# A change to a kernel

A Trainium2 kernel in raw Bass. Each change is traced through the code before it is run; then its result is given, and at the end why.

## The inputs

From the reference program:

~~~python
kernel_name = 'mk_prb_d1_jaxref_r4_b561d4'
_drawn_inputs = setup_inputs
def setup_inputs(seed: int=0):
    np.random.seed(seed)
    _w = jnp.asarray
    def _L0_attn_setup():
        import jax, jax.numpy as jnp
        import numpy as np
        D_MODEL = 512
        NUM_HEADS = 16
        DK = D_MODEL // NUM_HEADS
        key = jax.random.key(seed)
        kx, kq, kk, kv, ko = jax.random.split(key, 5)
        s = 1.0 / np.sqrt(D_MODEL)
        return {'x': jax.random.normal(kx, (4, 512, D_MODEL), dtype=jnp.float32), 'Wq': jax.random.normal(kq, (D_MODEL, D_MODEL), dtype=jnp.float32) * s, 'Wk': jax.random.normal(kk, (D_MODEL, D_MODEL), dtype=jnp.float32) * s, 'Wv': jax.random.normal(kv, (D_MODEL, D_MODEL), dtype=jnp.float32) * s, 'Wo': jax.random.normal(ko, (D_MODEL, D_MODEL), dtype=jnp.float32) * s}
    _L0_attn_in = _L0_attn_setup()
    def _L0_ffn_setup():
        import jax, jax.numpy as jnp
        import numpy as np
        B, S, H, I = (1, 64, 512, 1536)
        def _quantized_matmul(x, w, scale):
            wq = w.astype(jnp.float8_e4m3fn).astype(x.dtype)
            y = jnp.einsum('bsi,io->bso', x, wq)
            return y * scale
        key = jax.random.key(seed)
        ks = jax.random.split(key, 7)
        return {'x': jax.random.normal(ks[0], (B, S, H), dtype=jnp.float32), 'gate_w': jax.random.normal(ks[1], (H, I), dtype=jnp.float32) * 0.02, 'up_w': jax.random.normal(ks[2], (H, I), dtype=jnp.float32) * 0.02, 'down_w': jax.random.normal(ks[3], (I, H), dtype=jnp.float32) * 0.02, 'gate_scale': jax.random.uniform(ks[4], (I,), dtype=jnp.float32, minval=0.5, maxval=1.5), 'up_scale': jax.random.uniform(ks[5], (I,), dtype=jnp.float32, minval=0.5, maxval=1.5), 'down_scale': jax.random.uniform(ks[6], (H,), dtype=jnp.float32, minval=0.5, maxval=1.5)}
    _L0_ffn_in = _L0_ffn_setup()
    _d = {'L0_attn_x': _L0_attn_in['x'], 'L0_attn_Wq': _L0_attn_in['Wq'], 'L0_attn_Wk': _L0_attn_in['Wk'], 'L0_attn_Wv': _L0_attn_in['Wv'], 'L0_attn_Wo': _L0_attn_in['Wo'], 'L0_ffn_gate_w': _L0_ffn_in['gate_w'], 'L0_ffn_up_w': _L0_ffn_in['up_w'], 'L0_ffn_down_w': _L0_ffn_in['down_w'], 'L0_ffn_gate_scale': _L0_ffn_in['gate_scale'], 'L0_ffn_up_scale': _L0_ffn_in['up_scale'], 'L0_ffn_down_scale': _L0_ffn_in['down_scale']}
    _x0 = _d['L0_attn_x']
    _d['L0_attn_x'] = jax.random.normal(jax.random.fold_in(jax.random.key(seed), 1), (4, 1024, 512), dtype=_x0.dtype)
    del _x0
    return _d
def setup_inputs(seed=0):
    import zlib
    import numpy as np
    out = dict(_drawn_inputs(seed))
    spreads = {}
    factors = {}
    for name, (base, spread) in spreads.items():
        noise = np.random.default_rng([zlib.crc32(name.encode()), seed]).standard_normal(out[name].shape)
        drawn = base * np.exp(spread * noise) if base else spread * noise
        out[name] = jnp.asarray(drawn.astype(out[name].dtype))
    for name, factor in factors.items():
        out[name] = (out[name] * factor).astype(out[name].dtype)
    return out
~~~

## The kernel

This version passes the check below. Parts that the changes do not touch are left out, as marked.

~~~python
from contextlib import ExitStack
import concourse.bass as bass
from concourse import mybir
F32 = mybir.dt.float32
F16 = mybir.dt.float16
BF16 = mybir.dt.bfloat16
I32 = mybir.dt.int32
U32 = mybir.dt.uint32
ALU = mybir.AluOpType
ACT = mybir.ActivationFunctionType
AX = mybir.AxisListType
ds = bass.ds
P = 128
B, S, D = 4, 1024, 512
H, DK = 16, 32
# ... lines 16 to 18 left out
NH = B * H
# ... lines 20 to 22 left out
QB = S // P
VE = 2 * DK + 2
VN = 2 * DK + 1
# ... lines 26 to 36 left out
NIT = NH // HEADS_PER_IT
LAG = S // (2 * P)
# ... lines 39 to 54 left out
MB = 6
MQ = MB * P
# ... lines 57 to 72 left out
            at += w
U = 9
STEPS = HEADS_PER_IT * U
POOL_LOW = (1, 2, 4)
DVE_LOW = tuple(u for u in range(NE) if u not in POOL_LOW)
RING = 5
FU = 2
FP = FC // 2
E_STEP = {0: 0, 1: 1, 2: 2, 6: 3, 7: 4, 8: 5}
HIGH_STEP = {1: 0, 2: 1, 3: 2, 7: 3, 8: 4, 9: 5}
LOW_STEP = {2: 0, 3: 1, 4: 2, 8: 3, 9: 4, 10: 5}
ROW_SCORES_STEP = {1: 0, 3: 1}
ROW_MAX_STEP = {1: 0, 3: 1}
ROW_EXP_STEP = {2: 0, 5: 1}
ROW_HIGH_STEP = {3: 0, 6: 1}
ROW_LOW_STEP = {4: 0, 7: 1}
def low_parts(units, k):
    return len(units) * (k // NE) + sum(u <= k % NE for u in units)
# ... lines 91 to 97 stand in the diff
ADD_DOWN_STEP = {5: 0, 14: 1}
GATE_STEP = {4: 0, 6: 1, 8: 2, 14: 3, 16: 4, 18: 5, 22: 6, 23: 7, 25: 8, 27: 9, 31: 10, 33: 11}
UP_STEP = {5: 0, 7: 1, 13: 2, 15: 3, 17: 4, 18: 5, 22: 6, 24: 7, 26: 8, 27: 9, 31: 10, 34: 11}
TANH_STEP = {k + 1: f for k, f in UP_STEP.items()}
SWIGLU_STEP = {k + 2: f for k, f in UP_STEP.items()}
FUSE_STEP = {**{k + 3: f // 2 for k, f in UP_STEP.items() if f > 1 and f % 2 == 1}, 15: 0}
SPLIT_STEP = {12: 0, 20: 1}
PROJ_STEP = {19: [(0, 0)], 20: [(0, 1)], 21: [(0, 2)], 28: [(1, 0)], 29: [(1, 1)], 30: [(1, 2)]}
PROJ_PIECES = 3
NLATE = 4
ADD_OUT_STEP = {22: 0, 31: 1}
def at_step(table, it, k):
    found = [(table[k], it)] if k in table else []
    if k + STEPS in table and it > 0:
        found.append((table[k + STEPS], it - 1))
    return found
def of_head(table, n, u):
    found = [(table[u], n)] if u in table else []
# ... lines 116 to 118 left out
def wait(eng, sem, value):
    if value > 0:
        eng.wait_ge(sem, value)
class Rows:
    pass
def load_head(sp, rows, n, i):
    for dst, dram, parts in ((rows.q_st[i], rows.q_dram, (HI, LO, HI)), (rows.k_st[i], rows.k_dram, (HI, HI, LO))):
        for r, w in enumerate(parts):
            sp.dma_start(dst[r * DK:(r + 1) * DK, :], dram[w, ds(n, 1)].rearrange("a d t -> (a d) t")
# ... lines 128 to 131 left out
def store_row(sp, rows, i, m):
    sp.wait_ge(rows.mt_copied, m)
    sp.dma_start(rows.q_st[i][3 * DK:3 * DK + 2, 0:MQ], rows.m_row[i % 2][:, :]).then_inc(rows.row_loaded[i], 16)
def maxima_scores(nc, pe, rows, banks, m, i, units):
    part = slice(0, 3 * DK)
    for u in units:
        blk, k0, w = M_UNITS[u]
        wait(pe, rows.m_red, NM * m + u + 1 - len(banks))
        nc.tensor.matmul(banks[u % len(banks)][:, 0:w], rows.q_st[i][part, blk * P:(blk + 1) * P],
                         rows.k_st[i][part, k0:k0 + w], start=True, stop=True).then_inc(rows.m_mm, 1)
def row_maxima(nc, dve, rows, banks, m, par, units):
    mx = rows.mx[par]
    for u in units:
# ... lines 145 to 148 left out
        if len(banks) > 2:
            wait(dve, rows.m_red, NM * m + u - 1)
        src = banks[u % len(banks)][:, 0:w]
        at = mx[:, i:i + 1]
        if k0 + w == (i + 1) * P:
            if k0:
                dve.wait_ge(rows.m_red, NM * m + M_UNITS.index((i, 0, 512)) + 1)
            dve.wait_ge(rows.m_mm, NM * m + u + 1)
            ins = nc.vector.tensor_tensor_reduce(
                out=rows.junk[u % 2][:, 0:w], in0=src, in1=rows.mask[:, 512 - w:512], scale=1.0,
                scalar=at if k0 else MASKED, op0=ALU.add, op1=ALU.max, accum_out=at)
        else:
            dve.wait_ge(rows.m_mm, NM * m + u + 1)
            ins = nc.vector.tensor_reduce(at, src, AX.X, ALU.max)
        ins.then_inc(rows.m_red, 1)
def high_maxima(nc, act, rows, m, par):
    act.wait_ge(rows.m_red, NM * (m + 1))
    wait(act, rows.mt_mm, m)
    nc.scalar.mul(rows.m_part[:, 0:MB], rows.mx[par][:, :], -1.0 / MSCALE).then_inc(rows.m_hi, 1)
def low_maxima(nc, pool, rows, m, par):
    pool.wait_ge(rows.m_red, NM * (m + 1))
    nc.gpsimd.tensor_scalar(rows.m_neg[:, :], rows.mx[par][:, :], -1.0 / MSCALE, None, ALU.mult).then_inc(rows.m_neg_set, 1)
    pool.wait_ge(rows.m_neg_set, m + 1)
# ... lines 172 to 184 stand in the diff
    gate_w, up_w, down_w = ffn
    q_dram, k_dram, v_dram = rows.q_dram, rows.k_dram, rows.v_dram
    x_v = x.rearrange("b (u k p) d -> (b u) p k d", k=NB, p=P)
    GC = INNER // 2
    DCOL = D // NT
    gate_v = gate_w.rearrange("(k p) (h f) -> k h p f", p=P, h=2)
    up_v = up_w.rearrange("(k p) (h f) -> k h p f", p=P, h=2)
    down_v = down_w.rearrange("(c p) (t o) -> t p c o", p=P, o=DCOL)
    with ExitStack() as ctx:
        def sb(name, shape, dt):
            return ctx.enter_context(nc.sbuf_tensor(name, shape, dt))
        def sem(name):
            return ctx.enter_context(nc.semaphore(name))
        w_raw = [keep["shared"][:, :].rearrange("p (k d) -> p k d", k=KC)]
        w_raw += [sb(f"w_raw{m}", [P, KC, D], F32) for m in (1, 2)]
        w_part = [sb(f"w_part{i}", [P, 2, KC, D], F16) for i in range(2)]
        w_t = [sb(f"w_t{m}", [P, 2, KC, D], F16) for m in range(3)] + [wo_t]
        w_max = sb("w_max", [P, 4], F32)
        room = keep["res"][:, :, :].rearrange("p a d -> p (a d)")
        v_st = room[:, 0:H * NB * VE // 2].bitcast(F16).rearrange("p (h k e) -> p h k e", h=H, k=NB)
# ... lines 205 to 212 left out
        x_part = sb("x_part", [P, 2, KC, NB, P], F16)
        x_t = [sb(f"x_t{i}", [P, 2, KC, TILE], F16) for i in range(2)]
# ... lines 215 to 220 left out
        qk_st = [sb(f"qk_st{i}", [P, 2, TILE], F16) for i in range(8)]
        v_stored = keep["v_stored"]
# ... lines 223 to 276 left out
        early_banks = (bank[0], bank[1], bank[6], bank[7])
        @block.sync
        def _(sp):
# ... lines 280 to 286 left out
            def turn_x(w, t):
                sp.wait_ge((xhi_done, xlo_done)[w], t + 1)
                wait(sp, proj_mm, 12 * (t - 1))
                wait(sp, xt_stored, 32 * (t - 1))
# ... lines 291 to 302 left out
            def tile(t, par):
# ... lines 304 to 313 left out
                for c in range(8):
# ... lines 315 to 322 left out
                    if (t, c) == (NT - 1, 3):
                        store_row(sp, rows, 0, 1)
                    if (t, c) == (NT - 1, 5):
# ... lines 326 to 328 left out
                        sp.dma_start(keep["shared"][:, 0:KC * FT].bitcast(F16).rearrange("p (k t) -> p k t", t=FT),
                                     xn_dram[0:1].rearrange("a p w k t -> p (a w k) t")).then_inc(keep["xt_loaded"], 16)
                    dst = (q_dram if c < 4 else k_dram).rearrange(
                        "w (b c a) d (u t) -> b u c (a d) w t", b=B, c=KC, u=2)
                    sp.wait_ge(lo_done, 12 * t + c + 1)
                    sp.dma_start(dst[ds(t // 2, 1), ds(t % 2, 1), c % 4].rearrange("b u p w t -> p (b u w) t"),
# ... lines 335 to 350 left out
        def _(pool):
            nc.gpsimd.memset(ones[:, :], 1.0).then_inc(ones_ready, 1)
            nc.gpsimd.memset(ident[:, :], 0.0).then_inc(ident_zero, 1)
            pool.wait_ge(ident_zero, 1)
            nc.gpsimd.affine_select(out=ident[:, :], in_=ident[:, :], compare_op=ALU.not_equal, fill=1.0, base=0,
# ... lines 356 to 377 left out
            def x_low(t):
                pool.wait_ge(xhi_done, t + 1)
                pool.wait_ge(xt_mm, 4)
                wait(pool, x_turned[LO], 16 * (t - 1))
# ... lines 382 to 389 left out
            low_maxima(nc, pool, rows, 0, 0)
        def wmax_bank(m):
            return bank[(2, 0, 5, 0)[m]][:, 0:P]
        def pair_of_pieces(n):
            return bank[(0, 1, 6, 7)[n]][:, :].bitcast(F16).rearrange("p (k o) -> p k o", k=2)
        @block.scalar
        def _(act):
            def x_high(t):
                act.wait_ge(xn_done, t + 1)
                wait(act, xt_mm, 4 * min(t, 1))
                wait(act, x_turned[HI], 16 * (t - 1))
                wait(act, xlo_done, t)
# ... lines 402 to 407 left out
            def weights_high(m):
                act.wait_ge(winv_done, m + 1)
                wait(act, wt_mm, 4 * (m - 1))
# ... lines 411 to 416 left out
            def load_ffn_part(i, t):
                wait(act, rounded, FF_PARTS.index((i, t - 1)) + 1 if t else 0)
# ... lines 419 to 425 left out
            def load_x(t):
                wait(act, xn_done, t)
# ... lines 428 to 436 left out
            def tile(t, par):
                for c in range(12):
# ... lines 439 to 443 left out
                    if c < 8:
                        wait(act, qk_stored[c], 16 * t)
                        nc.scalar.copy(qk_st[c][:, HI, :], bank[2 + c % 4][:, :]).then_inc(hi_done, 1)
                    else:
                        wait(act, v_stored, 16 * t)
                        nc.scalar.copy(v_st[:, :, c - 8, DK:2 * DK],
                                       bank[2 + c % 4][:, :].rearrange("p (h d) -> p h d", d=DK)).then_inc(hi_done, 1)
# ... lines 451 to 460 left out
        def _(dve):
            def norm_statistics(t):
                dve.wait_ge(x_loaded, 16 * (t + 1))
                wait(dve, factor_link, FACTOR_LINKS * t)
# ... lines 465 to 471 left out
            def normalise(t):
                wait(dve, xhi_done, t)
                wait(dve, xlo_done, t)
# ... lines 475 to 489 left out
            def weights_max(m):
# ... lines 491 to 503 left out
                nc.vector.tensor_scalar(spread[:, m, :], ident[:, :], w_pow[:, at], None,
# ... lines 505 to 544 left out
            def magnitude(p):
# ... lines 546 to 551 left out
                wait(dve, rounded, p)
# ... lines 553 to 562 left out
            def take_step_off(p):
# ... lines 564 to 566 left out
                if i < 2:
                    dst = (wg8, wu8)[i][:, :, :].rearrange("p k (h f) -> p (k h) f", h=2)[:, t, :]
                else:
                    dst = wd8[:, :, t * DCOL:(t + 1) * DCOL]
                    mag, part = mag.rearrange("p (c o) -> p c o", c=FC), part.rearrange("p (c o) -> p c o", c=FC)
                nc.vector.scalar_tensor_tensor(dst, mag, -1.5 * 2.0 ** -99, part, ALU.mult, ALU.add
                                               ).then_inc(rounded, 1)
            def feed_forward_maxima():
# ... lines 575 to 582 left out
                for i in range(4):
                    last = nc.vector.tensor_scalar(spread[:, i, :], ident[:, :], ff4g[:, i:i + 1], None, ALU.mult)
                last.then_inc(ffspread, 1)
            def feed_forward_factors():
                dve.wait_ge(ffmax_mm, 1)
                step(nc.vector.tensor_reduce(ff4g[:, :], bank[0][:, :].rearrange("p (n q) -> p n q", q=P), AX.X,
# ... lines 589 to 624 left out
            def tile(t, par):
                plan = plan_of(t)
                for c in range(12):
# ... lines 628 to 633 left out
                    src = bank[2 + c % 4][:, :]
                    if c < 8:
                        nc.vector.tensor_tensor(qk_st[c][:, LO, :], src, qk_st[c][:, HI, :],
                                                ALU.subtract).then_inc(lo_done, 1)
                    else:
                        at = v_st[:, :, c - 8, :]
                        nc.vector.tensor_tensor(at[:, :, 0:DK], src.rearrange("p (h d) -> p h d", d=DK),
                                                at[:, :, DK:2 * DK], ALU.subtract).then_inc(lo_done, 1)
                    for what in plan.get(c, ()):
# ... lines 643 to 645 left out
                        elif name == "power":
# ... lines 647 to 649 left out
                        elif name == "low":
                            weights_low(int(m))
                        elif name == "maxima":
                            feed_forward_maxima()
                        elif name == "factors":
                            feed_forward_factors()
                        elif name == "magnitude":
                            magnitude(int(m))
                        elif name == "add":
                            add_step_of(int(m))
                        elif name == "off":
                            take_step_off(int(m))
                        elif name == "statistics":
                            norm_statistics(int(m))
                        elif name == "normalise":
                            normalise(int(m))
                    if t >= NT - 2:
                        head = t - (NT - 2)
                        if head == 0 and c == min(EARLY_MAXIMA[0]):
# ... lines 669 to 675 stand in the diff
            def fill(n, block, signal):
                dst = pair_of_pieces(n)
                for k in range(2):
                    for i in range(4):
                        kc = 2 * (n % 2) + k
                        mm = nc.tensor.transpose(dst[:, k, i * P:(i + 1) * P],
                                                 block(n // 2, i, kc), ident[:, :])
                mm.then_inc(signal, 1)
            def turn_weights(m):
                for n in range(4):
                    pe.wait_ge(w_hi_done if n < 2 else w_lo_done, m + 1)
                    wait(pe, wt_act if n % 2 == 0 else wt_dve, 2 * m + n // 2 - 1)
                    if m > 0:
                        pe.wait_ge(xt_act if n % 2 == 0 else xt_dve, 2)
                    pe.wait_ge(wpow_set, m + 1)
                    fill(n, lambda w, i, kc: w_part[m % 2][:, w, i, kc * P:(kc + 1) * P], wt_mm)
            def turn_first_x():
                for n in range(4):
# ... lines 694 to 699 left out
            def spread_ff_maxima():
                pe.wait_ge(rows.m_red, NM + (NM - 1) // len(early_banks) * len(early_banks) + 1)
                pe.wait_ge(ffspread, 1)
                nc.tensor.matmul(bank[0][:, :], ones[:, :], spread[:, :, :].rearrange("p n q -> p (n q)"), start=True,
# ... lines 704 to 715 left out
            def tile(t, par):
                for c in range(12):
# ... lines 718 to 724 left out
                    wait(pe, lo_done, 12 * t + c - 3)
                    first = True
                    for wp, xp in X_TERMS:
                        if c == 0 and xp == LO:
                            x_half_there(LO, t)
                        for kc in range(KC):
                            if c < 8:
                                o = c % 4
                                lhs, rhs = w_t[c // 4][:, wp, kc, o * P:(o + 1) * P], x_t[par][:, xp, kc, :]
                            else:
                                i = c - 8
                                lhs, rhs = x_t[par][:, xp, kc, i * P:(i + 1) * P], w_t[2][:, wp, kc, :]
                            mm = nc.tensor.matmul(bank[2 + c % 4][:, :], lhs, rhs, start=first,
                                                  stop=((wp, xp) == X_TERMS[-1] and kc == KC - 1))
                            first = False
                    mm.then_inc(proj_mm, 1)
                    if (t, c) in WMAX_SPREAD:
                        spread_max(WMAX_SPREAD[t, c])
                    for m in WEIGHTS_COPIED.get((t, c + 1), ()):
                        turn_weights(m)
                    if t >= NT - 2:
                        head = t - (NT - 2)
                        if c == min(EARLY_MAXIMA[head]):
                            pe.wait_ge(rows.q_loaded[head], 96)
# ... lines 749 to 755 stand in the diff
            pe.wait_ge(k_ones_set, 3)
def attend(nc, x, out, xn_dram, keep, rows, pair, bank):
    wo_t, wg8, wu8, wd8, ident, s_exp, s_neg, c_out, half_gs, c_ff, ds_row = (
        keep[n] for n in ("wo_t", "wg8", "wu8", "wd8", "ident", "s_exp", "s_neg", "c_out", "half_gs", "c_ff", "ds_row"))
    x_v = x.rearrange("b (i p) d -> (b i) p d", p=P)
    out_v = out.rearrange("b (i p) d -> (b i) p d", p=P)
    with ExitStack() as ctx:
        def sb(name, shape, dt):
            return ctx.enter_context(nc.sbuf_tensor(name, shape, dt))
        def sem(name):
            return ctx.enter_context(nc.semaphore(name))
        rows.q_st.append(sb("q_st3", [3 * DK + 2, S], F16))
        rows.k_st.append(sb("k_st3", [3 * DK + 2, S], F16))
        for i in (2, 3):
            rows.v_sb.append(sb(f"v_sb{i}", [P, QB, VE], F16))
        q_st, k_st, v_sb = rows.q_st, rows.k_st, rows.v_sb
        p32 = [sb(f"p32_{i}", [P, 512], F32) for i in range(RING)]
        probs = [sb(f"probs{i}", [P, 2, sum(UNIT_WIDTH)], F16) for i in range(2)]
        row32 = [sb(f"row32_{i}", [P, (ROWS[i] + 1) * P], F32) for i in range(2)]
        row16 = [sb(f"row16_{i}", [P, 2 * (ROWS[i] + 1) * P], F16) for i in range(2)]
        p_t = sb("p_t", [P, PT_SIZE], F16)
        row_top = sb("row_top", [P, 2], F32)
        row_bias = sb("row_bias", [P, 2], F32)
        mask_bf = sb("mask_bf", [P, P], mybir.dt.bfloat16)
        ident_bf = sb("ident_bf", [P, P], mybir.dt.bfloat16)
        rsum = sb("rsum", [P, QB // 2], F32)
        attn = sb("attn", [P, 2, QB, D], F32)
        a_part = sb("a_part", [P, 2, D], F16)
        a_t = sb("a_t", [P, 2, KC, P], F16)
        xt = keep["shared"][:, 0:KC * FT].bitcast(F16).rearrange("p (w k t) -> p w k t", w=2, k=KC)
        th = [sb(f"th{i}", [P, FT], F32) for i in range(2)]
        ga = sb("ga", [P, FT], F32)
        fu = [sb(f"fu{i}", [P, 2 * FT], F32) for i in range(FU)]
        fuse = sb("fuse", [P, 2, FC, FT], F16)
        ff_out = sb("ff_out", [P, D], F32)
        res = keep["res"]
        o_sb = [keep["shared"][:, KC * FT + i * D:KC * FT + (i + 1) * D] for i in range(2)]
# ... lines 793 to 798 stand in the diff
        xt_loaded = keep["xt_loaded"]
        xb_loaded = sem("xb_loaded")
        out_stored = [sem(f"out_stored{i}") for i in range(2)]
        ones_set = sem("ones_set2")
        e_mm = sem("e_mm")
        exp_done = sem("exp_done")
        diag_done = sem("diag_done")
        p_hi = sem("p_hi")
        p_lo_dve = sem("p_lo_dve")
        p_lo_pool = sem("p_lo_pool")
        bf_set = sem("bf_set")
        row_mm = sem("row_mm")
        row_red = sem("row_red")
        row_bias_set = sem("row_bias_set")
        row_exp = sem("row_exp")
        row_hi = sem("row_hi")
        row_lo = sem("row_lo")
        row_used = sem("row_used")
# ... lines 817 to 827 left out
        dn_link = sem("dn_link")
# ... lines 829 to 834 left out
        o_ready = sem("o_ready")
# ... lines 836 to 838 left out
        def over_iterations(step):
            for it in range(NIT):
                step(it, it >= LAG)
# ... lines 842 to 852 left out
        late_t = [p32[b][:, :].bitcast(F16).rearrange("p (w k t) -> p w k t", w=2, k=KC) for b in range(NLATE)]
        def of_late(b):
            return b % 2, NIT - LAG + b // 2
# ... lines 856 to 858 left out
        def _(sp):
            def load_tile(t):
                sp.dma_start(xt[:, :, :, :].rearrange("p w k t -> p (w k) t"),
                             xn_dram[ds(t, 1)].rearrange("a p w k t -> p (a w k) t")).then_inc(xt_loaded, 16)
            for i in range(2):
                sp.sem_inc(out_stored[i], 16)
            def turn_row(n, r):
                sp.wait_ge(row_lo, 2 * n + r + 1)
                wait(sp, row_used, 2 * n - r)
                w = 2 * row_width(r)
                sp.dma_start_transpose(p_t[:, PT_AT[r]:PT_AT[r] + w].rearrange("p (b t) -> p b t", t=P),
                                       row16[r][:, :]).then_inc(row_turned[r], 16)
            def iteration(it, with_out):
                for s in range(HEADS_PER_IT):
                    n = 4 * it + s
                    if n + 3 < NH:
                        wait(sp, e_mm, NE * n)
                        load_head(sp, rows, n + 3, (s + 3) % 4)
# ... lines 877 to 897 stand in the diff
                sp.dma_start_transpose(a_t[:, :, :, :].rearrange("p w k t -> p (w k) t"),
                                       a_part[:, :, :].rearrange("p w d -> p (w d)")).then_inc(turned, 16)
            def store_out(b, i, r):
                sp.wait_ge(o_ready, 2 * r + i + 1)
                sp.dma_start(out_v[ds(b, 1)].rearrange("a p d -> p (a d)"), o_sb[i][:, :]).then_inc(out_stored[i], 16)
            over_iterations(iteration)
            def turn_late(b):
                i, r = of_late(b)
                sp.wait_ge(split_done, 2 * r + i + 1)
                if b >= NLATE:
                    sp.wait_ge(op_mm, 2 * (NIT - LAG) + b - NLATE + 1)
                sp.dma_start_transpose(late_t[b % NLATE].rearrange("p w k t -> p (w k) t"),
                                       late_part[b % NLATE].rearrange("p w d -> p (w d)")).then_inc(late_turned[b % NLATE], 16)
            sp.wait_ge(p_lo_pool, len(POOL_LOW) * NH)
            sp.wait_ge(p_lo_dve, len(DVE_LOW) * NH)
            for b in range(NLATE):
                turn_late(b)
            for b in range(2 * LAG):
                if b + NLATE < 2 * LAG:
                    turn_late(b + NLATE)
                i, r = of_late(b)
                store_out(2 * r + i, i, r)
            for b in range(NLATE):
                sp.wait_ge(late_turned[b], 16 * 2 * LAG // NLATE)
            for i in range(2):
                sp.wait_ge(out_stored[i], 16 * (NIT + 1))
                sp.wait_ge(row_turned[i], 16 * NH)
# ... lines 925 to 929 left out
            sp.wait_ge(turned, 16 * 2 * (NIT - LAG))
        @block.gpsimd
        def _(pool):
# ... lines 933 to 936 left out
            nc.gpsimd.tensor_copy(ident_bf[:, :], ident[:, :]).then_inc(bf_set, 1)
            def add_down(i, t):
                at = res[:, ds(t % 4 * 2 + i, 1), :].rearrange("p a d -> p (a d)")
                pool.wait_ge(dn_link, 2 * t + i + 1)
# ... lines 941 to 950 left out
                if u not in DIAGONAL:
                    return
                pool.wait_ge(exp_done, NE * n + u + 1)
                blocks = 2 if DIAGONAL[u] else 1
                step = DIAGONAL[u] or P
                at = p32[(NE * n + u) % RING][:, :].rearrange("p (b q) -> p b q", q=P)
                at = at[:, 0:(blocks - 1) * (step // P) + 1:step // P, :]
                nc.gpsimd.affine_select(out=at, in_=at, compare_op=ALU.is_ge, fill=0.0, base=0,
                                        pattern=[[0, blocks], [1, P]], channel_multiplier=-1).then_inc(diag_done, 1)
            def low_of_row(r, n):
                pool.wait_ge(row_hi, 2 * n + r + 1)
                w = row_width(r)
                nc.gpsimd.tensor_tensor(row16[r][:, w:2 * w], row32[r][:, :], row16[r][:, 0:w],
                                        ALU.subtract).then_inc(row_lo, 1)
            def iteration(it, with_out):
                for s in range(HEADS_PER_IT):
                    n = 4 * it + s
                    for u in range(U):
# ... lines 969 to 980 stand in the diff
                            add_down(ADD_DOWN_STEP[k], it - 1)
                        if with_out and k - 1 in SPLIT_STEP:
                            i, r = SPLIT_STEP[k - 1], it - LAG
                            low_of_attention(i, r, a_part, attention_rows(i, r))
            over_iterations(iteration)
            take_low(pool, nc.gpsimd, POOL_LOW, 4, NH - 1, p_lo_pool)
            for k in range(STEPS, STEPS + 3):
                for p, t in at_step(FUSE_STEP, NIT - 1, k):
                    low_of_fuse(p, t)
            for b in range(2 * LAG):
                i, r = of_late(b)
                low_of_attention(i, r, late_part[b % NLATE], attention_rows(i, r))
                if b in (3, 5):
                    add_down((b - 3) // 2, NIT - 1)
        @block.scalar
        def _(act):
            def take_high(u, n):
                e, w = NE * n + u, UNIT_WIDTH[u]
# ... lines 999 to 1001 left out
                if u == 0:
                    wait(act, pv_mm, 2 * (n - 1))
                nc.scalar.copy(probs[n % 2][:, HI, u * 512:u * 512 + w], p32[e % RING][:, 0:w]).then_inc(p_hi, 1)
            def exponentials(u, n):
# ... lines 1006 to 1008 left out
                wait(act, p_lo_pool, low_parts(POOL_LOW, old))
                wait(act, p_lo_dve, low_parts(DVE_LOW, old))
                nc.scalar.activation(p32[e % RING][:, 0:w], st_bank[u % 2][:, 0:w],
                                     ACT.Exp, scale=s_exp[:, :]).then_inc(exp_done, 1)
            def exponentials_of_row(r, n):
                act.wait_ge(row_bias_set, 2 * n + r + 1)
                wait(act, row_lo, 2 * (n - 1) + r + 1)
                nc.scalar.activation(row32[r][:, :], row_bank[r][:, 0:row_width(r)], ACT.Exp,
                                     bias=row_bias[:, r:r + 1], scale=s_exp[:, :]).then_inc(row_exp, 1)
            def high_of_row(r, n):
                act.wait_ge(row_exp, 2 * n + r + 1)
                wait(act, row_turned[r], 16 * n)
                nc.scalar.copy(row16[r][:, 0:row_width(r)], row32[r][:, :]).then_inc(row_hi, 1)
            def tanh_of_gate(f, t):
                g = FC * t + f
                act.wait_ge(ff_mm, g + 1)
                wait(act, ga_done, g - 1)
                nc.scalar.activation(th[f % 2][:, :], ff_bank[f % 2][:, 0:FT], ACT.Tanh,
                                     scale=half_gs[:, f:f + 1]).then_inc(tanh_done, 1)
            def high_of_fuse(p, t):
                act.wait_ge(fu_done, FC * t + 2 * p + 2)
                if p == 0:
                    wait(act, down_mm, 2 * t)
                nc.scalar.copy(fuse_pair(HI, p), fu[p % FU][:, :]).then_inc(fuse_hi, 1)
            def iteration(it, with_out):
                for s in range(HEADS_PER_IT):
                    n = HEADS_PER_IT * it + s
                    for u in range(U):
# ... lines 1037 to 1045 left out
                        if u == 1 and n + 1 < NH:
# ... lines 1047 to 1051 left out
                        if with_out and k in SPLIT_STEP:
                            i, r = SPLIT_STEP[k], it - LAG
                            act.wait_ge(o_done, 2 * HEADS_PER_IT * it)
                            wait(act, turned, 16 * (2 * r + i))
                            nc.scalar.copy(a_part[:, HI, :], attention_rows(i, r)).then_inc(split_link, 1)
            over_iterations(iteration)
            take_high(NE - 1, NH - 1)
# ... lines 1059 to 1063 left out
            for b in range(2 * LAG):
                i, r = of_late(b)
                if b in (0, LAG):
                    act.wait_ge(o_done, 2 * NH - 1 + b // LAG)
# ... lines 1068 to 1071 left out
        def _(dve):
            def normalise(n, half):
# ... lines 1074 to 1079 left out
                blocks = slice(half * QB // 2, (half + 1) * QB // 2)
                dst = attn[:, ds(batch % 2, 1), blocks, ds(head * DK, DK)].rearrange("p a i d -> p (a i) d")
                nc.vector.tensor_tensor(dst, o_sum[:, :, :],
                                        rsum[:, :].unsqueeze(2).broadcast_to([P, QB // 2, DK]),
                                        ALU.mult).then_inc(o_done, 1)
            def add_output(i, r, src=misc):
# ... lines 1086 to 1088 left out
                nc.vector.scalar_tensor_tensor(
                    o_sb[i][:, :], src[:, :], c_out[:, 0:1],
                    res[:, ds(blk, 1), :].rearrange("p a d -> p (a d)"), ALU.mult, ALU.add).then_inc(o_ready, 1)
            def scale_down(i, t):
                dve.wait_ge(down_mm, 2 * t + i + 1)
                dve.wait_ge(res_done, 2 * t + i + 1)
                nc.vector.tensor_tensor(ff_out[:, :], misc[:, :], ds_row[:, :], ALU.mult).then_inc(dn_link, 1)
            def swiglu(f, t):
                g = FC * t + f
                dve.wait_ge(tanh_done, g + 1)
                wait(dve, fu_done, g)
                nc.vector.scalar_tensor_tensor(ga[:, :], th[f % 2][:, :], 1.0, ff_bank[f % 2][:, 0:FT],
                                               ALU.add, ALU.mult).then_inc(ga_done, 1)
                dve.wait_ge(ga_done, g + 1)
                if f % 2 == 0:
                    wait(dve, fuse_lo, g // 2 - FU + 1)
                at = fu[f // 2 % FU][:, f % 2 * FT:(f % 2 + 1) * FT]
                nc.vector.scalar_tensor_tensor(at, ff_bank[f % 2][:, FT:2 * FT], c_ff[:, f:f + 1],
                                               ga[:, :], ALU.mult, ALU.mult).then_inc(fu_done, 1)
            def maximum_of_row(r, n):
                dve.wait_ge(row_mm, 2 * n + r + 1)
                nc.vector.tensor_reduce(row_top[:, r:r + 1], row_bank[r][:, 0:row_width(r)], AX.X, ALU.max
                                        ).then_inc(row_red, 1)
                dve.wait_ge(row_red, 2 * n + r + 1)
                nc.vector.tensor_scalar(row_bias[:, r:r + 1], row_top[:, r:r + 1], s_neg[:, 0:1], None, ALU.mult
                                        ).then_inc(row_bias_set, 1)
            def iteration(it, with_out):
                for s in range(HEADS_PER_IT):
# ... lines 1117 to 1122 stand in the diff
                            swiglu(f, t)
                        if u in ROW_MAX_STEP:
                            maximum_of_row(ROW_MAX_STEP[u], n)
                        if n + 2 < NH:
# ... lines 1127 to 1134 stand in the diff
                            add_output(ADD_OUT_STEP[k], it - LAG)
                        if k in ADD_DOWN_STEP and it > 0:
                            scale_down(ADD_DOWN_STEP[k], it - 1)
            over_iterations(iteration)
            take_low(dve, nc.vector, DVE_LOW, NE - 1, NH - 1, p_lo_dve)
            for k in range(STEPS, STEPS + 3):
                for f, t in at_step(SWIGLU_STEP, NIT - 1, k):
                    swiglu(f, t)
            for half in range(2):
                normalise(NH - 1, half)
            for i in range(2):
                scale_down(i, NIT - 1)
            dve.wait_ge(res_done, 2 * (NIT - 1) + 1)
            for b in range(2 * LAG):
                i, r = of_late(b)
                if b == 2 * LAG - 2:
                    dve.wait_ge(res_done, 2 * NIT + 1)
                add_output(i, r, bank[2 + i])
        @block.tensor
        def _(pe):
            def scores(n, s, u):
                e = NE * n + u
                wait(pe, exp_done, e - 1)
# ... lines 1158 to 1165 left out
            def scores_of_row(n, s, r):
                if r == 0:
                    pe.wait_ge(rows.m_red, NM * min(n + 2, NH))
# ... lines 1169 to 1184 left out
            def values(n, s, i):
                if i in FIRST_ROW:
                    wait(pe, o_done, 2 * n + i // (QB // 2))
                if i in ROWS:
                    pe.wait_ge(row_turned[ROWS.index(i)], 16 * (n + 1))
                for j in range(i + 1):
                    for part in (HI, LO):
                        mm = nc.tensor.matmul(o_half[:, i % (QB // 2), :], probabilities(n, i, j, part),
                                              v_sb[s][:, j, 0:VN], start=(j == 0 and part == HI),
# ... lines 1194 to 1203 left out
            def feed_forward(h, f, it):
                if h == 0:
                    if f == 0:
                        pe.wait_ge(xt_loaded, 16 * (it + 1))
                    wait(pe, fu_done, FC * it + f - 1)
# ... lines 1209 to 1215 left out
            def down(i, piece, t):
# ... lines 1217 to 1219 left out
                for f in units:
                    for part in (HI, LO):
                        mm = nc.tensor.matmul(misc[:, :], fuse[:, part, f, i * P:(i + 1) * P], wd8[:, f, :],
# ... lines 1223 to 1225 left out
            def project(i, piece, r, out=misc, src=a_t):
                products = [(ap, wp, kc) for ap, wp in TERMS for kc in range(KC)]
                for m, (ap, wp, kc) in list(enumerate(products))[piece * 4:piece * 4 + 4]:
                    mm = nc.tensor.matmul(out[:, :], src[:, ap, kc, :], wo_t[:, wp, kc, :],
# ... lines 1230 to 1232 left out
            def iteration(it, with_out):
                first = it == 0
                r = it - LAG
                for s in range(HEADS_PER_IT):
                    n = 4 * it + s
                    for u in range(U):
                        k = s * U + u
                        if u == 0:
                            pe.wait_ge(row_loaded[s], 16 * (it + 1))
                        if s == 3 and u == 0 and first:
                            pe.wait_ge(ones_set, 1)
                        if u in E_STEP:
                            scores(n, s, E_STEP[u])
                        if u in ROW_SCORES_STEP:
                            scores_of_row(n, s, ROW_SCORES_STEP[u])
                        if n + 2 < NH:
                            units = M_STEP.get(u, ())
                            if 0 in units:
                                pe.wait_ge(q_loaded[(s + 2) % 4], 96 * ((it + 1) if s < 2 else (it + 2)))
                                pe.wait_ge(row_exp, 2 * n + 1)
                            maxima_scores(nc, pe, rows, m_bank, n + 2, (s + 2) % 4, units)
                        if n > 0:
                            if u in (1, 5):
                                start_values(n - 1, (s + 3) % 4, it if s == 0 else it + 1, 3 if u == 1 else NE)
# ... lines 1257 to 1273 stand in the diff
                        if k in UP_STEP:
                            feed_forward(1, UP_STEP[k], it)
# ... lines 1276 to 1282 stand in the diff
            start_values(NH - 1, 3, NIT, 3)
            for i in range(4):
                values(NH - 1, 3, i)
            pe.wait_ge(o_ready, 2 * (NIT - LAG))
            for piece in range(DOWN_PIECES - 1):
                down(0, piece, NIT - 1)
            start_values(NH - 1, 3, NIT, NE)
            for i in (7, 6, 5, 4):
                values(NH - 1, 3, i)
            down(0, DOWN_PIECES - 1, NIT - 1)
            pe.wait_ge(dn_link, 2 * NIT - 1)
            for piece in range(DOWN_PIECES):
                down(1, piece, NIT - 1)
            pe.wait_ge(row_exp, 2 * NH)
            for b in range(2 * LAG):
                i, r = of_late(b)
                pe.wait_ge(o_ready, 2 * r + i - 1)
                pe.wait_ge(late_turned[b % NLATE], 16 * (b // NLATE + 1))
                for piece in range(PROJ_PIECES):
                    project(i, piece, r, bank[2 + i], late_t[b % NLATE])
def build(nc, x, wq, wk, wv, wo, gate_w, up_w, down_w, gate_s, up_s, down_s, out):
    q_dram = nc.dram_tensor("q_parts", (2, NH, DK, S), F16, kind="Internal").ap()
    k_dram = nc.dram_tensor("k_parts", (2, NH, DK, S), F16, kind="Internal").ap()
    v_dram = nc.dram_tensor("v_parts", (NH, P, QB, VE), F16, kind="Internal").ap()
    xn_dram = nc.dram_tensor("xn_parts", (NIT, P, 2, KC, FT), F16, kind="Internal").ap()
    with ExitStack() as ctx:
        def sb(name, shape, dt):
            return ctx.enter_context(nc.sbuf_tensor(name, shape, dt))
        def sem(name):
            return ctx.enter_context(nc.semaphore(name))
        pair = [ctx.enter_context(nc.psum_tensor(f"pair{i}", [P, 2 * 512], F32)) for i in range(2)]
        bank = [pair[i // 2][:, i % 2 * 512:(i % 2 + 1) * 512] for i in range(4)]
        bank += [ctx.enter_context(nc.psum_tensor(f"bank{i}", [P, 512], F32)) for i in range(4, 8)]
        keep = {"wo_t": sb("wo_t", [P, 2, KC, D], F16), "wg8": sb("wg8", [P, KC, INNER], F16),
                "wu8": sb("wu8", [P, KC, INNER], F16), "wd8": sb("wd8", [P, FC, D], F16),
                "ident": sb("ident", [P, P], F16), "s_exp": sb("s_exp", [P, 1], F32),
# ... lines 1319 to 1321 left out
                "res": sb("res", [P, QB, D], F32), "v_stored": sem("v_stored"),
                "shared": sb("shared", [P, KC * D], F32), "xt_loaded": sem("xt_loaded")}
        rows = Rows()
        rows.q_dram, rows.k_dram, rows.v_dram = q_dram, k_dram, v_dram
        rows.q_st = [sb(f"q_st{i}", [3 * DK + 2, S], F16) for i in range(3)]
        rows.k_st = [sb(f"k_st{i}", [3 * DK + 2, S], F16) for i in range(3)]
        rows.v_sb = [sb(f"v_sb{i}", [P, QB, VE], F16) for i in range(2)]
        rows.mask = sb("mask", [P, 512], F32)
        rows.junk = [sb(f"junk{i}", [P, 512], mybir.dt.bfloat16) for i in range(2)]
        rows.mx = [sb(f"mx{i}", [P, MB], F32) for i in range(2)]
        rows.m_neg = sb("m_neg", [P, MB], F32)
        rows.m_part = sb("m_part", [P, 2 * MB], F16)
        rows.m_row = [sb(f"m_row{i}", [2 * MB, P], F16) for i in range(2)]
        rows.q_loaded = [sem(f"q_loaded{i}") for i in range(4)]
        rows.v_loaded = [sem(f"v_loaded{i}") for i in range(4)]
        rows.row_loaded = [sem(f"row_loaded{i}") for i in range(4)]
        rows.m_mm = sem("m_mm")
        rows.m_red = sem("m_red")
        rows.m_hi = sem("m_hi")
        rows.m_lo = sem("m_lo")
        rows.m_neg_set = sem("m_neg_set")
        rows.mt_mm = sem("mt_mm")
        rows.mt_copied = sem("mt_copied")
        prepare(nc, x, (wq, wk, wv, wo), (gate_w, up_w, down_w), (gate_s, up_s, down_s), xn_dram, keep, rows, bank)
        attend(nc, x, out, xn_dram, keep, rows, pair, bank)
# ... lines 1347 to 1363 left out
~~~

## The check

Each version is built for the chip and then run in the instruction-level simulator with its race detector on. The run must end, and the outputs must be finite and agree with the reference within bounds. A version can fail by a data race, a semaphore race, a deadlock, NaN or inf, wrong values, a read of memory that it has not written, or a refusal by the build. The simulator fills memory that was never written with NaN and refuses most reads of bytes that still belong to an earlier tile. The race detector takes semaphore waits and drains, with what follows from them, as order. Queue order serves between TensorE's matmuls and transposes, except in the row-tile case below; on another engine it does not order a compute instruction's write after an earlier compute instruction's read, whatever the distance. It also counts as data races, when nothing orders them, two engines on one PSUM bank and 32-partition quadrant, reads included; two matmuls from different row tiles of one tiling mode into one bank and quadrant; and two Pool instructions in which different Q7 cores both read or both write the same 16 partitions, the cores being counted from each operand's start partition. A wait on an engine's compute instruction covers its earlier compute instructions. Most reads of SBUF or PSUM bytes last written under another tensor's name are refused, padding included.

## Change 1, to the kernel above

~~~diff
--- before.py
+++ after.py
@@ -91,7 +91,7 @@
 M_STEP = {4: (0, 1), 5: (2,), 6: (3, 4), 7: (5,), 8: (6, 7)}
 PV_STEP = {1: (0, 1), 2: (2,), 3: (3,), 5: (7,), 6: (6,), 7: (5,), 8: (4,)}
 FIRST_ROW, LAST_ROW = (0, 7), (3, 4)
-ROW_STEP = {6: 0, 15: 1, 24: 2, 32: 3}
+ROW_STEP = {3: 0, 12: 1, 21: 2, 30: 3}
 DOWN_STEP = {0: [(0, 0), (0, 1)], 1: [(0, 2)], 2: [(0, 3)], 3: [(0, 4)], 4: [(0, 5)],
              9: [(1, 0), (1, 1)], 10: [(1, 2)], 11: [(1, 3)], 12: [(1, 4)], 13: [(1, 5)]}
 DOWN_PIECES = 6
@@ -172,13 +172,13 @@
     pool.wait_ge(rows.m_hi, m + 1)
     nc.gpsimd.tensor_tensor(rows.m_part[:, MB:2 * MB], rows.m_neg[:, :], rows.m_part[:, 0:MB],
                             ALU.subtract).then_inc(rows.m_lo, 1)
-def turn_maxima(nc, pe, rows, misc, ident, m):
+def turn_maxima(nc, pe, rows, dst, ident, m):
     pe.wait_ge(rows.m_lo, m + 1)
-    nc.tensor.transpose(misc[0:2 * MB, 0:P // 2].bitcast(F16), rows.m_part[:, :], ident[:, :]).then_inc(rows.mt_mm, 1)
-def copy_row(nc, dve, rows, misc, m, i, last_use):
+    nc.tensor.transpose(dst.bitcast(F16), rows.m_part[:, :], ident[:, :]).then_inc(rows.mt_mm, 1)
+def copy_row(nc, dve, rows, src, m, i, last_use):
     dve.wait_ge(rows.mt_mm, m + 1)
     wait(dve, rows.row_loaded[(i + 2) % 4], 16 * last_use)
-    nc.vector.tensor_copy(rows.m_row[i % 2][:, :], misc[0:2 * MB, 0:P // 2].bitcast(F16)).then_inc(rows.mt_copied, 1)
+    nc.vector.tensor_copy(rows.m_row[i % 2][:, :], src.bitcast(F16)).then_inc(rows.mt_copied, 1)
 def prepare(nc, x, weights, ffn, scales, xn_dram, keep, rows, bank):
     wo_t, wg8, wu8, wd8, ident, s_exp, s_neg, c_out, half_gs, c_ff, ds_row = (
         keep[n] for n in ("wo_t", "wg8", "wu8", "wd8", "ident", "s_exp", "s_neg", "c_out", "half_gs", "c_ff", "ds_row"))
@@ -669,7 +669,7 @@
                             dve.wait_ge(mask_set, 1)
                         row_maxima(nc, dve, rows, early_banks, head, head, EARLY_MAXIMA[head].get(c, ()))
                         if head == 1 and c == 1:
-                            copy_row(nc, dve, rows, bank[7], 0, 0, 0)
+                            copy_row(nc, dve, rows, bank[7][0:2 * MB, 0:P // 2], 0, 0, 0)
             over_tiles(tile)
         @block.tensor
         def _(pe):
@@ -749,7 +749,7 @@
                             wait(pe, rows.mt_copied, head)
                         maxima_scores(nc, pe, rows, early_banks, head, head, EARLY_MAXIMA[head].get(c, ()))
                         if head == 1 and c == 0:
-                            turn_maxima(nc, pe, rows, bank[7], ident, 0)
+                            turn_maxima(nc, pe, rows, bank[7][0:2 * MB, 0:P // 2], ident, 0)
                     if (t, c) == (NT - 1, 8):
                         spread_ff_maxima()
             over_tiles(tile)
@@ -793,6 +793,7 @@
         st_bank, m_bank = bank[0:2], bank[2:4]
         o_bank, ff_bank, misc = bank[4], bank[5:7], bank[7]
         o_half = o_bank[:, 0:QB // 2 * VN].rearrange("p (i e) -> p i e", e=VN)
+        turned_row = o_bank[0:2 * MB, QB // 2 * VN:QB // 2 * VN + P // 2]
         o_sum = o_bank[:, 512 - QB // 2 * DK:512].rearrange("p (i d) -> p i d", d=DK)
         row_bank = (pair[1], pair[0])
         q_loaded, v_loaded, row_loaded, mt_copied = rows.q_loaded, rows.v_loaded, rows.row_loaded, rows.mt_copied
@@ -877,21 +878,21 @@
                     if n + 2 < NH:
                         wait(sp, pv_mm, 2 * (n - 1))
                         load_v(sp, rows, n + 2, (s + 2) % 4)
-                    if with_out and s in (1, 2):
-                        turn_attention(s - 1, it - LAG)
-                    if with_out and s in (2, 3):
-                        store_out(2 * (it - LAG) + s - 2, s - 2, it - LAG)
                     if s == 3:
                         sp.wait_ge(keep["v_stored"], 16 * NT)
                         sp.dma_start(res[:, ds(it % 4 * 2, 2), :],
                                      x_v[ds(2 * it, 2)].rearrange("a p d -> p a d")).then_inc(xb_loaded, 16)
                     if n + 1 < NH:
                         store_row(sp, rows, (s + 1) % 4, n + 2)
-                    for r in range(2):
-                        turn_row(n, r)
+                    if with_out and s in (1, 2):
+                        turn_attention(s - 1, it - LAG)
+                    if with_out and s in (2, 3):
+                        store_out(2 * (it - LAG) + s - 2, s - 2, it - LAG)
+                    turn_row(n, 0)
                     if s == 3 and it < NIT - 1:
                         sp.wait_ge(ff_mm, FC * (it + 1))
                         load_tile(it + 1)
+                    turn_row(n, 1)
             def turn_attention(i, r):
                 sp.wait_ge(split_done, 2 * r + i + 1)
                 wait(sp, op_mm, 2 * r + i)
@@ -969,12 +970,12 @@
                         k = s * U + u
                         if u in E_STEP:
                             select(E_STEP[u], n)
+                        if u == 2 and n + 1 < NH:
+                            low_maxima(nc, pool, rows, n + 1, (s + 1) % 2)
                         for unit, head in of_head(LOW_STEP, n, u):
                             take_low(pool, nc.gpsimd, POOL_LOW, unit, head, p_lo_pool)
                         if u in ROW_LOW_STEP:
                             low_of_row(ROW_LOW_STEP[u], n)
-                        if u == 2 and n + 1 < NH:
-                            low_maxima(nc, pool, rows, n + 1, (s + 1) % 2)
                         for p, ti in at_step(FUSE_STEP, it, k):
                             low_of_fuse(p, ti)
                         if k in ADD_DOWN_STEP and it > 0:
@@ -1117,6 +1118,8 @@
                     n = 4 * it + s
                     for u in range(U):
                         k = s * U + u
+                        if k - 1 in ROW_STEP and n + 1 < NH:
+                            copy_row(nc, dve, rows, turned_row, n + 1, (s + 1) % 4, it if s == 0 else it + 1)
                         if u == 4 and n > 0:
                             normalise(n - 1, 0)
                         for f, t in at_step(SWIGLU_STEP, it, k):
@@ -1127,8 +1130,6 @@
                             row_maxima(nc, dve, rows, m_bank, n + 2, s % 2, M_STEP.get(u, ()))
                         for unit, head in of_head(LOW_STEP, n, u):
                             take_low(dve, nc.vector, DVE_LOW, unit, head, p_lo_dve)
-                        if k in ROW_STEP and n + 1 < NH:
-                            copy_row(nc, dve, rows, misc, n + 1, (s + 1) % 4, it if s == 0 else it + 1)
                         if u == U - 1 and n > 0:
                             normalise(n - 1, 1)
                         if with_out and k in ADD_OUT_STEP:
@@ -1257,17 +1258,15 @@
                             for i in PV_STEP.get(u, ()):
                                 values(n - 1, (s + 3) % 4, i)
                         if k in ROW_STEP and n + 1 < NH:
-                            if s in (0, 1) and not first:
-                                pe.wait_ge(dn_link, 2 * it - 1 + s)
-                            elif s in (2, 3) and with_out:
-                                pe.wait_ge(o_ready, 2 * r + s - 1)
-                            else:
-                                pe.wait_ge(mt_copied, n + 1)
-                            turn_maxima(nc, pe, rows, misc, ident, n + 1)
+                            pe.wait_ge(mt_copied, n + 1)
+                            turn_maxima(nc, pe, rows, turned_row, ident, n + 1)
                         if not first:
                             for i, piece in DOWN_STEP.get(k, ()):
                                 if piece == 0:
-                                    pe.wait_ge(mt_copied, 4 * it + 1 + i)
+                                    if i == 0 and r > 0:
+                                        pe.wait_ge(o_ready, 2 * r)
+                                    else:
+                                        wait(pe, dn_link, 2 * (it - 1) + i)
                                 down(i, piece, it - 1)
                         if k in GATE_STEP:
                             feed_forward(0, GATE_STEP[k], it)
@@ -1276,7 +1275,10 @@
                         if with_out:
                             for i, piece in PROJ_STEP.get(k, ()):
                                 if piece == 0:
-                                    pe.wait_ge(mt_copied, 4 * it + 3 + i)
+                                    if i == 0:
+                                        pe.wait_ge(dn_link, 2 * it)
+                                    else:
+                                        pe.wait_ge(o_ready, 2 * r + 1)
                                     pe.wait_ge(turned, 16 * (2 * r + i + 1))
                                 project(i, piece, r)
             over_iterations(iteration)
~~~

### Trace

**Step 1. Hunks in order.**
- `ROW_STEP` moves from {6, 15, 24, 32} to {3, 12, 21, 30}, which is u = 3 in each s (9 steps per head).
- `turn_maxima` and `copy_row` take an AP instead of `misc`. The two early calls pass `bank[7][0:2 * MB, 0:P // 2]`, the same bytes as before.
- `turned_row` is new: `o_bank` (bank 4), partitions 0 to 11, columns 260 to 323.
- SP: `turn_attention` and `store_out` move below the `res` load and `store_row`. `load_tile` moves between the two `turn_row` calls.
- Pool: `low_maxima` goes ahead of `take_low` within u = 2.
- DVE: `copy_row` goes to the head of step k where k-1 is in `ROW_STEP`, so u = 4, ahead of `normalise(n-1, 0)`.
- PE: ahead of the `turn_maxima` call the branch of waits becomes one on `mt_copied`; its own `m_lo` wait stays. `down` and `project` now wait on `dn_link` and `o_ready` instead of `mt_copied`.

**Step 2. Is `turned_row` a legal, free region?** VN = 65, so `o_half` covers columns 0 to 259. `o_sum` covers 384 to 511. Columns 260 to 323 touch neither. [12, 64] fp32 bitcasts to [12, 128] fp16, starting at byte 1040, a multiple of 4, with unit step and an even count. The Trainium skill's PSUM page says a 2-byte transpose lands in place under those conditions. The tensor name is that of bank 4 for write and read alike. Legal.

**Step 3. Does the transpose clear bits in the middle of an accumulation?** It clears bank 4's written-bits for quadrant 0. `values(n-1, ., 3)` runs earlier in the same u = 3 step, and its j loop ends before the transpose is issued. Each group opens with `start=(j == 0 and part == HI)`, so the next group, i = 7 at u = 5, starts afresh. Only bits are cleared, so the data of i = 0 to 3 stays for `normalise`.

**Step 4. PE against DVE on bank 4.** Once `values(n-1, ., 3)` is done, `normalise(n-1, 0)` could be ready while the transpose still writes the bank. On DVE, however, `copy_row` now stands before it and holds at `dve.wait_ge(rows.mt_mm, m + 1)`, so `normalise` follows the transpose. The next PE write, i = 7, waits for `o_done` ≥ 2(n-1)+1, and that increment comes after `copy_row` on DVE. Before the transpose, i = 0 waited for `o_done` ≥ 2(n-1), which covers head n-2. For n = 0 there is no `normalise`. The copy of m = 1 is followed by `store_row`, which waits `mt_copied` ≥ 2 and increments `row_loaded[1]`. PE waits for that at n = 1, u = 0, before `values(0, ., 0)`. Closed for first, middle and last heads.

**Step 5. `misc` without the row transposes.** The order of users is down 0, down 1, project 0, project 1.
- it = 1: down 0 waits `dn_link` ≥ 0, which is nothing, and it is the first `misc` user in the loop. Down 1 waits `dn_link` ≥ 1, which is `scale_down(0, 0)`.
- it = 4, r = 0: down 0 waits `dn_link` ≥ 6. Project 0 waits `dn_link` ≥ 8, which is `scale_down(1, 3)`. Project 1 waits `o_ready` ≥ 1.
- it = 15, r = 11: down 0 waits `o_ready` ≥ 22, which is `add_output(1, 10)`.

Each producer sits earlier in DVE's program (k = 5, 14, 22, and 31 of the previous iteration). The order is complete and no cycle shows.

**Step 6. Does the maxima chain still advance?** `low_maxima` for n+1 needs `m_red` ≥ NM(n+2), whose reductions ran during head n-1, and `m_hi`, whose ACT call lies in lines left out. With that increment supplied, PE at u = 3 gets `m_lo` and DVE at u = 4 gets `mt_mm`. DVE's new wait needs PE only up to u = 3, whose `o_done` needs come from the previous head. No cycle in what is printed.

**Step 7. SP reordering: can the queue block?** `store_row` at head n waits for `mt_copied` ≥ n+2, met at u = 4. At s = 1, `turn_attention(0)` needs the split of k = 12 and 13. At s = 2, `turn_attention(1)` needs k = 20 and 21, and `store_out(…, 0, r)` needs `add_output` at k = 22. At s = 3, `store_out(…, 1, r)` needs k = 31, which depends on project 1 at k = 28 to 30, which needs the `turned` issued at s = 2. `load_tile` needs `ff_mm` through k = 34. None of these needs a later SP entry. No deadlock shows.

**Step 8. What did the old position of `store_out` protect?** At s = 3 the old queue ran `store_out(2r+1, 1, r)` first, with `sp.wait_ge(o_ready, 2 * r + i + 1)`, which is `o_ready` ≥ 2r+2. Only then came the load into `res[:, ds(it % 4 * 2, 2), :]`. In the new queue the load precedes that wait.

Take it = 4, s = 3, n = 19, r = 0. The load writes `res` slots 0 and 1 with x blocks 8 and 9. Slots 0 and 1 hold t = 0, because `add_down` uses `t % 4 * 2 + i`. `add_output(i, 0)` must read slot i, since `store_out` writes out blocks 0 and 1. The `blk` line itself is left out, but eight slots filled by `it % 4 * 2` and summed at `t % 4 * 2 + i` leave only that place for block 2r+i.

`add_output(1, 0)` runs on DVE at k = 31, that is s = 3, u = 4. Its input, project 1, runs on PE at k = 28 to 30.

**Step 9. Does another wait order the load after that read?** SP waits ahead of the load at s = 3, beside those of `store_row` and `turn_attention(1, 0)` at s = 2:
- `e_mm` ≥ NE·19: scores through head 18 only.
- `pv_mm` ≥ 36: values through head 17 only.
- `v_stored`: from the preparation phase.
- From s = 2: `o_ready` ≥ 1 through `store_out(0, 0, 0)`, which covers `add_output(0, 0)` only.
- From s = 2: `turn_row(18, 0)` and `turn_row(18, 1)`, through `row_lo` of head 18.

None reaches k = 31 of the same iteration. In the other direction, `add_output(1, 0)` is not shown to wait for this load and must not, since it needs the old contents. So the DMA write of slot 1 and the DVE read of slot 1 are unordered at it = 4, and so are those of slot `it % 4 * 2 + 1` at each later iteration through 15. The load can be issued as head 18's scores end, well before project 1 finishes, so the block could also come out with wrong values.

**Step 10. Remaining places.** `load_tile` keeps its `ff_mm` wait. `turn_row(n, 1)` keeps its own waits on `row_lo` and `row_used`. `store_row` moving before `turn_attention` keeps its `mt_copied` wait. Nothing further is found.

**Step 11. Weighing.** The new PSUM region, the `misc` waits and the queue order hold. The `res` load has lost the `o_ready` ≥ 2r+2 wait that kept it behind `add_output(1, r)`. The lack of order holds on every schedule, and overwritten values would be a consequence of it. The forecast is a data race on `res`, first in iteration 4.

Verdict before the run: it fails with a data race (chance of passing: 4 in 100).

### Result

The version failed with a data race.

~~~text
RaceCondition: Single-core race (core 0)
READ(res) without proper synchronization with prior op WRITE(res) that updates xb_loaded to 80, but this READ only waited on xb_loaded >= 64. The prior op is SDMA packets on HWDGE queue of SP (qSPDynamicHW) engines 0,1,2,3,4,5,6,7,8,9,10,11,12,13,14,15 (#340 on engine 0).
Prior Instruction I-3709 :  SP DMACopy wait:S[v_stored]>=128 out=[dt.float32@res_set:[[4096, 128], [512, 2], [1, 512]]] in=[dt.float32@in_L0_attn_x_set+524288:[[512, 128], [65536, 2], [1, 512]]] queue=qSPDynamicHW mode=Copy oob_is_err=True cce_op=AluOpType.bypass single_packet=False ant_dge_precooked=True  update:S[xb_loaded]+=16
Current Instruction I-12166 : DVE TensorScalarPtr wait:S[out_stored1]>=16 out=[dt.float32@shared_set+1536:[[2048, 128], [1, 512]]] in=[dt.float32@bank7_set:[[512, 128], [1, 512]], dt.float32@c_out_set:[[1, 128], [1, 1]], dt.float32@res_set+512:[[4096, 128], [1, 512]]] op0=AluOpType.mult reverse0=False op1=AluOpType.add reverse1=False apply_transpose=False is_tensor_scalar_addr=False is_scalar_tensor_tensor=True is_tensor_tensor_scan=False negate_second_output=False  update:S[o_ready]++1
~~~

## Trying a fix

Steps 8 and 9 found it. xb_loaded 80 is iteration 4's load, source offset 524288 = block 8; `res_set+512` is slot 1, read by `add_output(1, 0)`. The load must again follow `store_out` at s = 3, whose `o_ready` ≥ 2r+2 supplies the order; `store_row` can stay first.

~~~diff
--- before.py
+++ after.py
@@ -879,8 +879,4 @@
                         wait(sp, pv_mm, 2 * (n - 1))
                         load_v(sp, rows, n + 2, (s + 2) % 4)
-                    if s == 3:
-                        sp.wait_ge(keep["v_stored"], 16 * NT)
-                        sp.dma_start(res[:, ds(it % 4 * 2, 2), :],
-                                     x_v[ds(2 * it, 2)].rearrange("a p d -> p a d")).then_inc(xb_loaded, 16)
                     if n + 1 < NH:
                         store_row(sp, rows, (s + 1) % 4, n + 2)
@@ -889,4 +885,8 @@
                     if with_out and s in (2, 3):
                         store_out(2 * (it - LAG) + s - 2, s - 2, it - LAG)
+                    if s == 3:
+                        sp.wait_ge(keep["v_stored"], 16 * NT)
+                        sp.dma_start(res[:, ds(it % 4 * 2, 2), :],
+                                     x_v[ds(2 * it, 2)].rearrange("a p d -> p a d")).then_inc(xb_loaded, 16)
                     turn_row(n, 0)
                     if s == 3 and it < NIT - 1:
~~~

At s = 3 the queue passes `o_ready` ≥ 2r+2 before it overwrites slots 0 and 1, so both reads of `add_output` precede the load. That wait needs k = 31, and project 1 needs only the `turned` of s = 2, so no cycle appears. `store_row` stays ahead of both calls. What remains is a second fault in iterations 5 to 15 or in the tail, which the stopped run could have hidden; this weighs little. Chance of passing: 90 in 100.

The patched version passed the check.

The pass bears out the cause; the patched version was not run on a chip. The patch cures the fault. It puts the load back behind `store_out` at s = 3 and keeps the rest of the change. "must again follow `store_out`" is too strong: an `o_ready` ≥ 2r+2 wait ahead of the load would do too. "needs only the `turned`" is false: project 1 also waits for `o_ready` ≥ 2r+1, without a cycle.

## Why change 1 failed

The rule comes from the code and the message: a slot that a compute engine reads may be refilled by a DMA only behind waits or drains, or what follows from them, that cover its last read. Before the change, the wait in `store_out` protected it. A chip could be harmed too: the Trainium skill's DMA page makes a semaphore wait on the issuing sequencer the ordering, so new x could overwrite the residual early (not run).

The trace in hindsight. Steps 8 and 9 decided it and hold. Step 8 inferred the left-out `blk` line from the slot arithmetic; the read at `res_set+512` confirms slot 1 at r = 0. Step 6 left the ACT call for `m_hi` open. The patched version differs from the failing one only in the load's position, so its pass settles in the simulator that the `turned_row` region, the `misc` waits, `m_hi` and the remaining SP order hold.

To carry over. When entries are reordered on one queue, list what each wait passed over was protecting for later entries, and check that another wait still gives that order.
